# A change to a kernel

A Trainium2 kernel in Tile. Each change is traced through the code before it is run; then its result is given, and at the end why.

## The inputs

From the reference program:

~~~python
kernel_name = 'mk_prb_d1_jaxref_r2_24aaca'
_drawn_inputs = setup_inputs
def setup_inputs(seed: int=0):
    np.random.seed(seed)
    _w = jnp.asarray
    def _L0_attn_setup():
        import jax, jax.numpy as jnp
        import numpy as np
        EMB = 512
        HEADS = 16
        HEAD_DIM = EMB // HEADS
        key = jax.random.key(seed)
        ks = jax.random.split(key, 5)
        B, N = (2, 1024)
        x = jax.random.normal(ks[0], (B, N, EMB), dtype=jnp.float32)
        lim_qkv = 1.0 / np.sqrt(EMB)
        qkv_w = jax.random.uniform(ks[1], (3 * EMB, EMB), minval=-lim_qkv, maxval=lim_qkv, dtype=jnp.float32)
        qkv_b = jax.random.uniform(ks[2], (3 * EMB,), minval=-lim_qkv, maxval=lim_qkv, dtype=jnp.float32)
        proj_w = jax.random.uniform(ks[3], (EMB, EMB), minval=-lim_qkv, maxval=lim_qkv, dtype=jnp.float32)
        proj_b = jax.random.uniform(ks[4], (EMB,), minval=-lim_qkv, maxval=lim_qkv, dtype=jnp.float32)
        return {'x': x, 'qkv_w': qkv_w, 'qkv_b': qkv_b, 'proj_w': proj_w, 'proj_b': proj_b}
    _L0_attn_in = _L0_attn_setup()
    def _L0_ffn_setup():
        import jax, jax.numpy as jnp
        import numpy as np
        TOP_K = 2
        key = jax.random.key(seed)
        ks = jax.random.split(key, 6)
        B, S, D, E = (8, 2048, 512, 8)
        s = 1.0 / np.sqrt(D)
        return {'x': jax.random.normal(ks[0], (B, S, D), dtype=jnp.float32), 'Wr': jax.random.normal(ks[1], (D, E), dtype=jnp.float32) * s, 'br': jnp.zeros((E,), dtype=jnp.float32), 'W1': jax.random.normal(ks[2], (E, D, D), dtype=jnp.float32) * s, 'b1': jnp.zeros((E, D), dtype=jnp.float32), 'W2': jax.random.normal(ks[3], (E, D, D), dtype=jnp.float32) * s, 'b2': jnp.zeros((E, D), dtype=jnp.float32)}
    _L0_ffn_in = _L0_ffn_setup()
    _d = {'L0_attn_x': _L0_attn_in['x'], 'L0_attn_qkv_w': _L0_attn_in['qkv_w'], 'L0_attn_qkv_b': _L0_attn_in['qkv_b'], 'L0_attn_proj_w': _L0_attn_in['proj_w'], 'L0_attn_proj_b': _L0_attn_in['proj_b'], 'L0_ffn_Wr': _L0_ffn_in['Wr'], 'L0_ffn_br': _L0_ffn_in['br'], 'L0_ffn_W1': _L0_ffn_in['W1'], 'L0_ffn_b1': _L0_ffn_in['b1'], 'L0_ffn_W2': _L0_ffn_in['W2'], 'L0_ffn_b2': _L0_ffn_in['b2']}
    _x0 = _d['L0_attn_x']
    _d['L0_attn_x'] = jax.random.normal(jax.random.fold_in(jax.random.key(seed), 1), (4, 2048, 512), dtype=_x0.dtype)
    del _x0
    return _d
def setup_inputs(seed=0):
    import zlib
    import numpy as np
    out = dict(_drawn_inputs(seed))
    spreads = {'L0_ffn_br': (0.0, 0.1), 'L0_ffn_b1': (0.0, 0.1), 'L0_ffn_b2': (0.0, 0.1)}
    factors = {'L0_attn_qkv_w': 3.531, 'L0_attn_qkv_b': 4.175, 'L0_attn_proj_b': 3.037}
    for name, (base, spread) in spreads.items():
        noise = np.random.default_rng([zlib.crc32(name.encode()), seed]).standard_normal(out[name].shape)
        drawn = base * np.exp(spread * noise) if base else spread * noise
        out[name] = jnp.asarray(drawn.astype(out[name].dtype))
    for name, factor in factors.items():
        out[name] = (out[name] * factor).astype(out[name].dtype)
    return out
~~~

## The kernel

This version passes the check below. Lines that stand in the diff are not repeated here, as marked.

~~~python
from contextlib import ExitStack
import concourse.bass as bass
import concourse.tile as tile
from concourse import mybir
from concourse.bass import ds, ts
# ... lines 6 to 11 stand in the diff
AX = mybir.AxisListType
SP = mybir.EngineType.SP
P = 128
HEADS = 16
HD = 32
GH = P // HD
# ... lines 18 to 23 stand in the diff
    tc: tile.TileContext,
    x: bass.AP,
    qkv_wT: bass.AP,
    qkv_bT: bass.AP,
    v_b: bass.AP,
    proj_wT: bass.AP,
    proj_b: bass.AP,
    Wr: bass.AP,
    br: bass.AP,
    W1: bass.AP,
    b1T: bass.AP,
    W2: bass.AP,
    b2: bass.AP,
    out: bass.AP,
):
    nc = tc.nc
    B, N, D = x.shape
    E = Wr.shape[1]
    DC = D // P
    NT = N // P
    NCH = N // CH
# ... lines 45 to 344 stand in the diff
    d = np.asarray(i["L0_attn_proj_b"]).shape[0]
    return {
        "x": i["L0_attn_x"],
        "qkv_wT": np.asarray(i["L0_attn_qkv_w"]).T,
        "qkv_bT": qkv_b.reshape(-1, P).T,
        "v_b": qkv_b[2 * d :].reshape(1, -1),
        "proj_wT": np.asarray(i["L0_attn_proj_w"]).T,
        "proj_b": np.asarray(i["L0_attn_proj_b"]).reshape(1, -1),
        "Wr": i["L0_ffn_Wr"],
        "br": np.asarray(i["L0_ffn_br"]).reshape(1, -1),
        "W1": i["L0_ffn_W1"],
        "b1T": b1.reshape(b1.shape[0], -1, P).transpose(0, 2, 1),
        "W2": i["L0_ffn_W2"],
        "b2": i["L0_ffn_b2"],
    }
def kernel(**inputs):
    import numpy as _np
    import concourse.bacc as _bacc
    import concourse.tile as _tile
    from concourse import mybir as _mybir
    from concourse.bass_utils import run_bass_kernel_spmd as _run
    nc = _bacc.Bacc("TRN2", target_bir_lowering=False, num_devices=1)
    arrays, args = {}, []
    for name, a in _laid_out(inputs).items():
        a = _np.ascontiguousarray(a)
        arrays[f"in_{name}_dram"] = a
        args.append(nc.dram_tensor(f"in_{name}_dram", a.shape, _mybir.dt.from_np(a.dtype), kind="ExternalInput").ap())
    shape = arrays["in_x_dram"].shape
    args.append(nc.dram_tensor("out_0_dram", shape, _mybir.dt.from_np(_np.dtype("float32")), kind="ExternalOutput").ap())
    with _tile.TileContext(nc) as tc:
        block_kernel(tc, *args)
    r = _run(nc, [arrays], core_ids=[0])
    return r.results[0]["out_0_dram"]
~~~

## The check

Each version is built for the chip and then run in the instruction-level simulator with its race detector on. The run must end, and the outputs must be finite and agree with the reference within bounds. A version can fail by a data race, a semaphore race, a deadlock, NaN or inf, wrong values, a read of memory that it has not written, or a refusal by the build. The simulator fills memory that was never written with NaN and refuses most reads of bytes that still belong to an earlier tile. Tile gives a tile its slot at its first write; tiles of one tag take their slots in the order in which the code first writes them, while other ready work may be reordered; a deadlock over slots is found when the kernel is built. The race detector takes semaphore waits and drains, with what follows from them, as order. Queue order serves between TensorE's matmuls and transposes, except in the row-tile case below; on another engine it does not order a compute instruction's write after an earlier compute instruction's read, whatever the distance. It also counts as data races, when nothing orders them, two engines on one PSUM bank and 32-partition quadrant, reads included; two matmuls from different row tiles of one tiling mode into one bank and quadrant; and two Pool instructions in which different Q7 cores both read or both write the same 16 partitions, the cores being counted from each operand's start partition. A wait on an engine's compute instruction covers its earlier compute instructions. Most reads of SBUF or PSUM bytes last written under another tensor's name are refused, padding included.

## Change 1, to the kernel above

~~~diff
--- before.py
+++ after.py
@@ -6,6 +6,7 @@
 from concourse.masks import make_identity
 from concourse._compat import with_exitstack
 F32 = mybir.dt.float32
+BF16 = mybir.dt.bfloat16
 U32 = mybir.dt.uint32
 AF = mybir.ActivationFunctionType
 ALU = mybir.AluOpType
@@ -18,6 +19,108 @@
 TOP_K = 2
 EPS = 1e-5
 CH = 512
+AHEAD = 6
+WARN = 4
+class Plan:
+    def __init__(self, B, DC, NCH, NT, TPC):
+        self.per_group = NCH * NT
+        self.per_seq = DC * self.per_group
+        self.units = B * self.per_seq
+        self.lead = NT + AHEAD
+        self.items = {}
+        self.extra = {}
+        self.uses = []
+        self.first_load = {}
+        slots = list(range(-self.lead, 0)) + list(range(1, self.units, 2))
+        fixed = {}
+        for G in range(1, B * DC):
+            base = (G - 1) * self.per_group
+            b, g = divmod(G, DC)
+            for c in range(NCH):
+                for n, kind in enumerate(("k", "v", "q")):
+                    fixed[base + 2 * (6 + 4 * c + n) + 1] = (kind, b, g, c)
+        for b in range(1, B):
+            q1 = (b - 1) * self.per_seq + self.per_group
+            q2 = q1 + self.per_group
+            for n in range(NT):
+                self.extra.setdefault(q1 + 2 * (16 + n) + 1, []).append(("stats", b, n))
+                self.extra.setdefault(q2 + 2 * (1 + n) + 1, []).append(("normal", b, n))
+                self.extra.setdefault(q2 + 2 * (2 + n) + 1, []).append(("turn", b, n))
+            self.extra.setdefault(q2 + 1, []).append(("root", b, 0))
+            for c in range(NCH):
+                self.first_load[("xf", (b, c))] = self.first_load[("xq", (b, c))] = (
+                    q2 + 2 * (2 + TPC * c + TPC - 1) + 1 + 2
+                )
+        ffn = []
+        for b in range(B):
+            t0 = slots[0] if b == 0 else self.first_load[("xf", (b, 0))] + WARN
+            for c in range(NCH):
+                part = [("w1", b, c, k, f) for k in range(TOP_K) for f in range(DC)]
+                part += [("w2", b, c, k, i) for k in range(TOP_K) for i in range(TPC)]
+                ffn.append((t0, part))
+        proj = []
+        for b in range(B):
+            for qc in range(NCH):
+                if b == B - 1 and qc >= NCH - 2:
+                    continue
+                done = (b + 1) * self.per_seq - self.per_group + NT * (qc + 1) + 14
+                self.first_load[("xl", ("at", b, qc))] = done + 1
+                proj.append((done + 1 + WARN, [("proj", b, qc, i) for i in range(TPC)]))
+        current = []
+        for s in slots:
+            if s in fixed:
+                self.items[s] = [fixed.pop(s)]
+                continue
+            if not current:
+                for queue in (proj, ffn):
+                    if queue and queue[0][0] <= s:
+                        current = queue.pop(0)[1]
+                        break
+            if current:
+                self.items[s] = [current.pop(0)]
+        assert not fixed and not proj and not ffn and not current, (proj, ffn, current)
+        for s in slots:
+            for it in self.items.get(s, []):
+                for tag, key in self.needs(it):
+                    self.uses.append((s, tag, key))
+            for kind, b, n in self.extra.get(s, []):
+                if kind in ("stats", "normal"):
+                    self.uses.append((s, "xl", (kind, b, n // TPC)))
+        self.uses.append((self.units, "wb", ("proj",)))
+        for s, tag, key in self.uses:
+            if tag == "prow":
+                self.first_load[tag, key] = 0
+    @staticmethod
+    def needs(item):
+        kind, b = item[:2]
+        if kind in "kqv":
+            g, c = item[2:]
+            return [("xq", (b, c)), ("w" + kind, g)]
+        if kind == "w1":
+            c, k, f = item[2:]
+            return [("xf", (b, c)), ("w1", (b, k, f))]
+        if kind == "w2":
+            c, k, i = item[2:]
+            return [("wb", ("w2", b, k)), ("row", (b, c, i))]
+        qc, i = item[2:]
+        return [("xl", ("at", b, qc)), ("wb", ("proj",)), ("prow", (b, qc, i))]
+    def loads(self, bufs, start):
+        live, last = {}, {}
+        out = {}
+        for s, tag, key in self.uses:
+            tiles = live.setdefault(tag, [])
+            if key not in [t[0] for t in tiles]:
+                free = start
+                if len(tiles) == bufs[tag]:
+                    free = tiles.pop(0)[1]
+                at = max(free, s - 2 * WARN, start, self.first_load.get((tag, key), start))
+                assert at < s, (s, tag, key, at, free)
+                out.setdefault(at, []).append((s, tag, key))
+                tiles.append([key, s])
+            for t in tiles:
+                if t[0] == key:
+                    t[1] = s
+        return {at: sorted(v, key=lambda e: e[0]) for at, v in out.items()}
 @with_exitstack
 def block_kernel(
     ctx: ExitStack,
@@ -45,300 +148,474 @@
     TPC = CH // P
     SCALE = float(HD) ** -0.5
     PSUM = bass.MemoryType.PSUM
+    plan = Plan(B, DC, NCH, NT, TPC)
+    LEAD = plan.lead
+    ctx.enter_context(tc.manual_schedule())
     const = ctx.enter_context(tc.tile_pool(name="const", bufs=1))
-    expert = ctx.enter_context(tc.tile_pool(name="expert", bufs=1))
-    xnt_pool = ctx.enter_context(tc.tile_pool(name="xnt", bufs=NCH))
-    att_pool = ctx.enter_context(tc.tile_pool(name="att", bufs=DC))
-    work = ctx.enter_context(tc.tile_pool(name="work", bufs=5))
+    kv_pool = ctx.enter_context(tc.tile_pool(name="kv", bufs=2 * NCH))
     p_pool = ctx.enter_context(tc.tile_pool(name="p", bufs=4))
-    rows = ctx.enter_context(tc.tile_pool(name="rows", bufs=3))
-    shifts = ctx.enter_context(tc.tile_pool(name="shifts", bufs=2))
-    small = ctx.enter_context(tc.tile_pool(name="small", bufs=4))
-    ps = ctx.enter_context(tc.tile_pool(name="ps", bufs=3, space=PSUM))
-    ps_acc = ctx.enter_context(tc.tile_pool(name="ps_acc", bufs=1, space=PSUM))
-    def big(name):
-        return ps.tile([P, 2, CH], F32, tag="big", name=name)
+    pair = ctx.enter_context(tc.tile_pool(name="pair", bufs=2))
+    stream = ctx.enter_context(tc.tile_pool(name="stream", bufs=1))
+    small = ctx.enter_context(tc.tile_pool(name="small", bufs=2))
+    ps_s = ctx.enter_context(tc.tile_pool(name="ps_s", bufs=4, space=PSUM))
+    ps_m = ctx.enter_context(tc.tile_pool(name="ps_m", bufs=2, space=PSUM))
+    def bank(name):
+        return ps_s.tile([P, CH], F32, tag="bank", name=name)
+    def rows_of(j):
+        return slice(j * HD, (j + 1) * HD)
+    xn_dram, att_dram, part_dram = {}, {}, {}
+    for b in range(B):
+        for c in range(NCH):
+            xn_dram[b, c] = tc.dram_tile([P, DC, CH], F32, name=f"xn_dram_{b}_{c}")
+            att_dram[b, c] = tc.dram_tile([P, DC, CH], F32, name=f"att_dram_{b}_{c}")
+            for i in range(TPC):
+                part_dram[b, c, i] = tc.dram_tile([P, D], F32, name=f"part_dram_{b}_{c}_{i}")
+    BUFS = {"xq": 1, "xf": 1, "xl": 1, "wk": 1, "wq": 1, "wv": 1, "w1": 4, "wb": 2, "row": 4,
+            "prow": 2}
+    held = {}
+    experts = {}
+    def expert(b, k):
+        if (b, k) not in experts:
+            experts[b, k] = nc.values_load(
+                chosen[b : b + 1, k : k + 1], engines=[SP], min_val=0, max_val=E - 1,
+                skip_runtime_bounds_check_because="max_index gives columns of E scores",
+            )
+        return experts[b, k]
+    def x_rows(b, c):
+        return x[b, ts(c, CH), :].rearrange("(t p) d -> p t d", p=P)
+    def load(tag, key):
+        name = f"{tag}_" + "_".join(str(k) for k in (key if isinstance(key, tuple) else (key,)))
+        shape = {"xq": [P, DC, CH], "xf": [P, DC, CH], "xl": [P, TPC, D], "wb": [P, DC, D],
+                 "row": [P, D], "prow": [P, D]}.get(tag, [P, DC, P])
+        t = stream.tile(shape, F32, tag=tag, name=name, bufs=BUFS[tag])
+        held[tag, key] = t
+        if tag in ("xq", "xf"):
+            nc.sync.dma_start(t, xn_dram[key])
+        elif tag == "xl" and key[0] == "at":
+            nc.sync.dma_start(t, att_dram[key[1:]])
+        elif tag == "xl":
+            nc.sync.dma_start(t, x_rows(*key[1:]))
+        elif tag in ("wq", "wk", "wv"):
+            col = "qkv".index(tag[1]) * D + key * P
+            nc.sync.dma_start(t, qkv_wT.rearrange("(c p) n -> p c n", p=P)[:, :, col : col + P])
+        elif tag == "w1":
+            b, k, f = key
+            src = W1[ds(expert(b, k), 1)].rearrange("o (c p) f -> p (o c) f", p=P)
+            nc.sync.dma_start(t, src[:, :, ts(f, P)])
+        elif tag == "wb" and key[0] == "proj":
+            nc.sync.dma_start(t, proj_wT.rearrange("(c p) n -> p c n", p=P))
+        elif tag == "wb":
+            src = W2[ds(expert(*key[1:]), 1)].rearrange("o (c p) f -> p (o c) f", p=P)
+            nc.sync.dma_start(t, src)
+        elif tag == "row":
+            b, c, i = key
+            nc.sync.dma_start(t, x[b, c * CH + i * P : c * CH + (i + 1) * P, :])
+        else:
+            nc.sync.dma_start(t, part_dram[key])
+        return t
     ident = const.tile([P, P], F32, name="ident")
     make_identity(nc, ident)
-    ones = const.tile([P, P], F32, name="ones")
+    ident_b = const.tile([P, P], BF16, name="ident_b")
+    nc.vector.tensor_copy(ident_b, ident)
+    ones = const.tile([P, HD], F32, name="ones")
     nc.gpsimd.memset(ones, 1.0)
+    ones_b = const.tile([P, P], BF16, name="ones_b")
+    nc.gpsimd.memset(ones_b, 1.0)
     spread = []
     for i in range(2):
-        t = const.tile([P, GH, HD], F32, name=f"spread{i}")
+        t = const.tile([P, TPC, GH, HD], BF16, name=f"spread{i}")
         nc.gpsimd.memset(t, 0.0)
         spread.append(t)
-    first = const.tile([B, D], F32, name="first")
+    first = pair.tile([B, D], F32, tag="att", name="first")
     nc.sync.dma_start(first, x[:, 0, :])
+    x_first = []
+    for c, tag in enumerate(("xl", "xf", "h", "h")):
+        t = stream.tile([P, TPC, D], F32, tag=tag, name=f"x_0_{c}", bufs=2 if tag == "h" else 1)
+        x_first.append(t)
+    nc.sync.dma_start(x_first[0], x_rows(0, 0))
     wr_sb = const.tile([P, DC, E], F32, name="wr_sb")
     nc.sync.dma_start(wr_sb, Wr.rearrange("(c p) e -> p c e", p=P))
     br_sb = const.tile([B, E], F32, name="br_sb")
     nc.sync.dma_start(br_sb, br.to_broadcast([B, E]))
-    def load_x(b, c):
-        t = work.tile([P, TPC, D], F32, tag="work", name=f"x_{b}_{c}")
-        nc.sync.dma_start(t, x[b, ts(c, CH), :].rearrange("(t p) d -> p t d", p=P))
-        return t
-    x_chunks = {(0, 0): load_x(0, 0)}
-    wqkv = const.tile([P, DC, 3 * D], F32, name="wqkv")
-    wqkv_src = qkv_wT.rearrange("(c p) n -> p c n", p=P)
-    for i in range(3):
-        nc.sync.dma_start(wqkv[:, :, ts(i, D)], wqkv_src[:, :, ts(i, D)])
     bqkv = const.tile([P, 3 * DC], F32, name="bqkv")
     nc.sync.dma_start(bqkv, qkv_bT)
     bv_bc = const.tile([P, D], F32, name="bv_bc")
+    for tag in ("wk", "wq"):
+        load(tag, 0)
+    nc.sync.dma_start(x_first[1], x_rows(0, 1))
+    load("wv", 0)
     nc.sync.dma_start(bv_bc, v_b.to_broadcast([P, D]))
-    pb_bc = const.tile([P, D], F32, name="pb_bc")
-    nc.sync.dma_start(pb_bc, proj_b.to_broadcast([P, D]))
-    wproj = const.tile([P, DC, D], F32, name="wproj")
-    nc.sync.dma_start(wproj, proj_wT.rearrange("(c p) n -> p c n", p=P))
-    nc.gpsimd.tensor_scalar(wproj, wproj, 2.0, None, ALU.mult)
-    def layernorm(t, n, name):
+    for c in range(2, NCH):
+        nc.sync.dma_start(x_first[c], x_rows(0, c))
+    def stats(mv, n, t):
+        st = small.tile([P, 6], F32, tag="st", name="st")
         np_ = t.shape[0]
-        mv = small.tile([P, TPC, 2], F32, tag="mv", name=f"mv_{name}")
-        for i in range(n):
-            st = small.tile([P, 6], F32, tag="st", name=f"st_{name}_{i}")
-            nc.vector.bn_stats(st[:np_], t[:, i, :])
-            nc.vector.bn_aggr(mv[:np_, i, :], st[:np_])
-        sd = small.tile([P, TPC], F32, tag="sd", name=f"sd_{name}")
-        nc.vector.tensor_scalar(sd[:np_, :n], mv[:np_, :n, 1], EPS, None, ALU.add)
-        nc.scalar.activation(sd[:np_, :n], sd[:np_, :n], AF.Sqrt)
-        nc.vector.reciprocal(sd[:np_, :n], sd[:np_, :n])
-        for i in range(n):
-            nc.vector.tensor_scalar(
-                t[:, i, :], t[:, i, :], mv[:np_, i, 0:1], sd[:np_, i : i + 1],
-                ALU.subtract, ALU.mult,
-            )
-    layernorm(first.rearrange("p (o d) -> p o d", o=1), 1, "first")
-    pt = big("first_ps")
+        nc.vector.bn_stats(st[:np_], t)
+        nc.vector.bn_aggr(mv[:np_, n, :], st[:np_])
+    def root(mv, sd, nb, a, z, np_=P):
+        nc.vector.tensor_scalar(sd[:np_, a:z], mv[:np_, a:z, 1], EPS, None, ALU.add)
+        nc.scalar.activation(sd[:np_, a:z], sd[:np_, a:z], AF.Sqrt)
+        nc.vector.reciprocal(sd[:np_, a:z], sd[:np_, a:z])
+        nc.gpsimd.tensor_tensor(nb[:np_, a:z], mv[:np_, a:z, 0], sd[:np_, a:z], ALU.mult)
+        nc.gpsimd.tensor_scalar(nb[:np_, a:z], nb[:np_, a:z], -1.0, None, ALU.mult)
+    def normal(t, sd, nb, n):
+        np_ = t.shape[0]
+        nc.scalar.activation(
+            t, t, AF.Identity, bias=nb[:np_, n : n + 1], scale=sd[:np_, n : n + 1]
+        )
+    def stat_tiles(b):
+        return [
+            small.tile([P, NT] + s, F32, tag=t, name=f"{t}_{b}")
+            for t, s in (("mv", [2]), ("sd", []), ("nb", []))
+        ]
+    def turn(dst, t, i, name):
+        pt = bank(f"xt_{name}")
+        for d in range(DC):
+            nc.tensor.transpose(pt[:, ts(d, P)], t[:, ts(d, P)], ident)
+        nc.vector.tensor_copy(dst[:, :, ts(i, P)], pt.rearrange("p (d t) -> p d t", d=DC))
+    mv, sd, nb = stat_tiles("first")
+    stats(mv, 0, first)
+    root(mv, sd, nb, 0, 1, B)
+    normal(first, sd, nb, 0)
+    pt = bank("first_ps")
     for c in range(DC):
-        nc.tensor.transpose(pt[:, 0, c * B : (c + 1) * B], first[:, ts(c, P)], ident[:B, :B])
+        nc.tensor.transpose(pt[:, c * B : (c + 1) * B], first[:, ts(c, P)], ident[:B, :B])
     firstT = const.tile([P, DC, B], F32, name="firstT")
-    nc.vector.tensor_copy(firstT.rearrange("p c b -> p (c b)"), pt[:, 0, : DC * B])
-    sc = big("route_ps")
+    nc.vector.tensor_copy(firstT.rearrange("p c b -> p (c b)"), pt[:, : DC * B])
+    sc = bank("route_ps")
     for c in range(DC):
         nc.tensor.matmul(
-            sc[:B, 0, :E], firstT[:, c, :], wr_sb[:, c, :], start=(c == 0), stop=(c == DC - 1)
+            sc[:B, :E], firstT[:, c, :], wr_sb[:, c, :], start=(c == 0), stop=(c == DC - 1)
         )
     scores = const.tile([B, E], F32, name="scores")
-    nc.vector.tensor_tensor(scores, sc[:B, 0, :E], br_sb, ALU.add)
+    nc.vector.tensor_tensor(scores, sc[:B, :E], br_sb, ALU.add)
     best = const.tile([B, 8], F32, name="best")
     chosen = const.tile([B, 8], U32, name="chosen")
     nc.vector.max(best, scores)
     nc.vector.max_index(chosen, best, scores)
-    def load_experts(b):
-        w1s, w2s, b1s, b2s = [], [], [], []
-        for k in range(TOP_K):
-            e = nc.values_load(
-                chosen[b : b + 1, k : k + 1], engines=[SP], min_val=0, max_val=E - 1,
-                skip_runtime_bounds_check_because="max_index gives columns of E scores",
-            )
-            w1 = expert.tile([P, DC, D], F32, tag=f"w1_{k}", name=f"w1_{b}_{k}")
-            nc.sync.dma_start(
-                w1, W1[ds(e, 1)].rearrange("o (c p) f -> p (o c) f", p=P)
-            )
-            bb1 = expert.tile([P, DC], F32, tag=f"b1_{k}", name=f"b1_{b}_{k}")
-            nc.sync.dma_start(bb1, b1T[ds(e, 1)].rearrange("o p c -> p (o c)"))
-            w2 = expert.tile([P, DC, D], F32, tag=f"w2_{k}", name=f"w2_{b}_{k}")
-            nc.sync.dma_start(
-                w2, W2[ds(e, 1)].rearrange("o (c p) f -> p (o c) f", p=P)
-            )
-            bb2 = rows.tile([P, D], F32, tag="row", name=f"b2_{b}_{k}")
-            nc.sync.dma_start(bb2, b2[ds(e, 1), :].to_broadcast([P, D]))
-            w1s.append(w1)
-            w2s.append(w2)
-            b1s.append(bb1)
-            b2s.append(bb2)
-        bias = expert.tile([P, D], F32, tag="bias", name=f"bias_{b}")
-        nc.vector.tensor_tensor(bias, b2s[0], b2s[1], ALU.add)
-        nc.vector.scalar_tensor_tensor(bias, bias, 0.5, pb_bc, ALU.mult, ALU.add)
-        return w1s, w2s, b1s, bias
-    def phase_a(b, c):
-        t = x_chunks.pop((b, c), None)
-        if t is None:
-            t = load_x(b, c)
-        layernorm(t, TPC, f"{b}_{c}")
-        xnT = xnt_pool.tile([P, DC, CH], F32, tag="xnT", name=f"xnT_{b}_{c}")
-        for i in range(TPC):
-            pt = big(f"xt_{b}_{c}_{i}")
-            for d in range(DC):
-                nc.tensor.transpose(pt[:, 0, ts(d, P)], t[:, i, ts(d, P)], ident)
-            nc.any.tensor_copy(
-                xnT[:, :, ts(i, P)], pt[:, 0, :].rearrange("p (d t) -> p d t", d=DC)
-            )
-        return xnT
-    def project_qk(b, g, xnT, which):
-        t = work.tile([P, N], F32, tag="work", name=f"{'qk'[which]}T_{b}_{g}")
-        col = which * D + g * P
-        for cc in range(NCH // 2):
-            pp = big(f"{'qk'[which]}ps_{b}_{g}_{cc}")
-            for h in range(2):
+    kT, qT, vs = {}, {}, {}
+    hT, bias, b1s = {}, {}, {}
+    def with_bias(dst, src, col, on_dve):
+        if on_dve:
+            nc.vector.tensor_scalar(dst, src, col, None, ALU.add)
+        else:
+            nc.scalar.activation(dst, src, AF.Identity, bias=col)
+    def qkv(kind, b, g, c, xn, w, on_dve=False):
+        pp = bank(f"{kind}ps_{b}_{g}_{c}")
+        if kind == "v":
+            t = kv_pool.tile([P, TPC, P], F32, tag="v", name=f"v_{b}_{g}_{c}")
+            for i in range(TPC):
                 for d in range(DC):
                     nc.tensor.matmul(
-                        pp[:, h, :], wqkv[:, d, col : col + P], xnT[2 * cc + h][:, d, :],
-                        start=(d == 0), stop=(d == DC - 1),
-                    )
-            nc.vector.tensor_scalar(
-                t[:, ts(cc, 2 * CH)], pp.rearrange("p h n -> p (h n)"),
-                bqkv[:, which * DC + g : which * DC + g + 1], None, ALU.add,
-            )
-        return t
-    def project_v(b, g, xnT):
-        t = work.tile([P, NT, P], F32, tag="work", name=f"v_{b}_{g}")
-        col = 2 * D + g * P
-        for cc in range(NT // 8):
-            pp = big(f"vps_{b}_{g}_{cc}")
-            for i in range(8):
-                kt = 8 * cc + i
-                for d in range(DC):
-                    nc.tensor.matmul(
-                        pp[:, i // TPC, ts(i % TPC, P)],
-                        xnT[kt // TPC][:, d, ts(kt % TPC, P)], wqkv[:, d, col : col + P],
+                        pp[:, ts(i, P)], xn[:, d, ts(i, P)], w[:, d, :],
                         start=(d == 0), stop=(d == DC - 1),
                     )
             nc.vector.tensor_tensor(
-                t[:, ts(cc, 8), :], pp.rearrange("p h (t n) -> p (h t) n", t=TPC),
-                bv_bc[:, ts(g, P)].rearrange("p (o n) -> p o n", o=1).to_broadcast([P, 8, P]),
+                t, pp.rearrange("p (t n) -> p t n", t=TPC),
+                bv_bc[:, ts(g, P)].rearrange("p (o n) -> p o n", o=1).to_broadcast([P, TPC, P]),
                 ALU.add,
             )
-        return t
-    class RowMax:
-        def __init__(self, b, g, qc, qT, kT):
-            self.name, self.qc, self.qT, self.kT = f"{b}_{g}_{qc}", qc, qT, kT
-            self.negm = shifts.tile([P, CH], F32, tag="negm", name=f"negm_{self.name}")
-            self.ready = None
-        def unit(self, u):
-            self.flush()
-            i, kc = divmod(u, NCH)
-            if kc == 0:
-                self.mx = small.tile([P, GH, NCH], F32, tag="mx", name=f"mx_{self.name}_{i}")
-            pp = [big(f"m{h}_{self.name}_{u}") for h in range(2)]
+            vs[b, g, c] = t
+            return
+        t = kv_pool.tile([P, CH], F32, tag=kind, name=f"{kind}T_{b}_{g}_{c}",
+                         bufs=2 * NCH if kind == "k" else NCH + 2)
+        for d in range(DC):
+            nc.tensor.matmul(pp, w[:, d, :], xn[:, d, :], start=(d == 0), stop=(d == DC - 1))
+        col = "qkv".index(kind) * DC + g
+        with_bias(t, pp, bqkv[:, col : col + 1], on_dve)
+        (kT if kind == "k" else qT)[b, g, c] = t
+    def dense(item, U, on_dve):
+        kind, b = item[:2]
+        tiles = [held[n] for n in plan.needs(item)]
+        if kind in "kqv":
+            qkv(kind, *item[1:], *tiles, on_dve=on_dve)
+        elif kind == "w1":
+            c, k, f = item[2:]
+            xn, w = tiles
+            if f == 0:
+                hT[k] = stream.tile([P, DC, CH], F32, tag="h", name=f"h_{b}_{c}_{k}", bufs=2)
+            pp = bank(f"hps_{b}_{c}_{k}_{f}")
+            for d in range(DC):
+                nc.tensor.matmul(pp, w[:, d, :], xn[:, d, :], start=(d == 0), stop=(d == DC - 1))
+            with_bias(hT[k][:, f, :], pp, b1s[b, k][:, f : f + 1], on_dve)
+            if f == DC - 1:
+                at = U + 2 if U > 0 or U == -1 else U + 1
+                curves[at] = hT[k]
+        elif kind == "w2":
+            c, k, i = item[2:]
+            w, row = tiles
+            pp = bank(f"ops_{b}_{c}_{k}_{i}")
+            for f in range(DC):
+                nc.tensor.matmul(
+                    pp, hT[k][:, f, ts(i, P)], w[:, f, :], start=(f == 0), stop=(f == DC - 1)
+                )
+            nc.vector.scalar_tensor_tensor(row, pp, 0.5, row, ALU.mult, ALU.add)
+            if k == TOP_K - 1:
+                later(U + 2, lambda: nc.sync.dma_start(part_dram[b, c, i], row))
+        else:
+            qc, i = item[2:]
+            at, w, row = tiles
+            pp = bank(f"prps_{b}_{qc}_{i}")
+            for g in range(DC):
+                nc.tensor.matmul(
+                    pp, at[:, g, ts(i, P)], w[:, g, :], start=(g == 0), stop=(g == DC - 1)
+                )
+            finish(b, qc, i, pp, row, U)
+    def finish(b, qc, i, pp, row, U):
+        tok = qc * CH + i * P
+        nc.vector.tensor_tensor(row, pp, row, ALU.add)
+        later(U + 2, lambda: nc.sync.dma_start(out[b, tok : tok + P, :], row))
+    def load_bias(b):
+        t = small.tile([P, D], F32, tag="bias", name=f"bias_{b}")
+        other = stream.tile([P, D], F32, tag="prow", name=f"b2_{b}", bufs=BUFS["prow"])
+        pb = stream.tile([P, D], F32, tag="prow", name=f"pb_{b}", bufs=BUFS["prow"])
+        nc.sync.dma_start(t, b2[ds(expert(b, 0), 1), :].to_broadcast([P, D]))
+        nc.sync.dma_start(other, b2[ds(expert(b, 1), 1), :].to_broadcast([P, D]))
+        nc.sync.dma_start(pb, proj_b.to_broadcast([P, D]))
+        for k in range(TOP_K):
+            b1s[b, k] = small.tile([P, DC], F32, tag=f"b1_{k}", name=f"b1_{b}_{k}")
+            nc.sync.dma_start(b1s[b, k], b1T[ds(expert(b, k), 1)].rearrange("o p c -> p (o c)"))
+        bias[b] = t
+        return t, other, pb
+    def sum_bias(t, other, pb):
+        nc.gpsimd.tensor_tensor(t, t, other, ALU.add)
+        nc.gpsimd.tensor_scalar(t, t, 0.5, None, ALU.mult)
+        nc.gpsimd.tensor_tensor(t, t, pb, ALU.add)
+    mv, sd, nb = stat_tiles(0)
+    for c in range(NCH):
+        t = x_first[c]
+        for i in range(TPC):
+            stats(mv, c * TPC + i, t[:, i, :])
+        root(mv, sd, nb, c * TPC, (c + 1) * TPC)
+        xn = stream.tile([P, DC, CH], F32, tag="xs" if c % 2 == 0 else "xq", name=f"xnT_0_{c}")
+        for i in range(TPC):
+            normal(t[:, i, :], sd, nb, c * TPC + i)
+            turn(xn, t[:, i, :], i, f"0_{c}_{i}")
+        nc.sync.dma_start(xn_dram[0, c], xn)
+        for kind in "kqv":
+            qkv(kind, 0, 0, c, xn, held["w" + kind, 0])
+    def place(u):
+        rest, kt = divmod(u, NT)
+        rest, qc = divmod(rest, NCH)
+        return (*divmod(rest, DC), qc, kt)
+    mx, negm, sacc, psums, sums, pT = {}, {}, {}, {}, {}, {}
+    curves, waiting, ends = {}, {}, []
+    def later(u, do):
+        waiting.setdefault(u, []).append(do)
+    def score_max(u, pair_of, tiles):
+        b, g, qc, n = place(u)
+        i, kc = divmod(n, NCH)
+        h = pair_of
+        if n == 0 and (b, g, qc) not in mx:
+            mx[b, g, qc] = small.tile([P, GH, TPC, NCH], F32, tag="mx", name=f"mx_{b}_{g}_{qc}")
+        t = ps_m.tile([P, 2, CH], F32, tag="m", name=f"m{h}_{u}")
+        for j in (2 * h, 2 * h + 1):
+            r = rows_of(j)
+            nc.tensor.matmul(
+                t[:, j % 2, :], qT[b, g, qc][r, ts(i, P)], kT[b, g, kc][r, :],
+                start=True, stop=True,
+            )
+        tiles.append((mx[b, g, qc][:, 2 * h : 2 * h + 2, i, kc], t))
+    def shift(u, heads, tiles):
+        b, g, qc, kt = place(u)
+        for j in heads:
+            tiles[j] = bank(f"s{j}_{u}")
+            r = rows_of(j)
+            nc.tensor.matmul(
+                tiles[j], ones_b[r, :], negm[b, g, qc][r, :], start=True, stop=False
+            )
+    def score(u, heads, tiles):
+        b, g, qc, kt = place(u)
+        for j in heads:
+            r = rows_of(j)
+            nc.tensor.matmul(
+                tiles[j], kT[b, g, kt // TPC][r, ts(kt % TPC, P)], qT[b, g, qc][r, :],
+                start=False, stop=True,
+            )
+    def weigh(u):
+        b, g, qc, kt = place(u)
+        acc = bank(f"acc_{u}")
+        for n in range(2):
             for j in range(GH):
-                r = slice(j * HD, (j + 1) * HD)
+                r = rows_of(j)
                 nc.tensor.matmul(
-                    pp[j // 2][:, j % 2, :],
-                    self.qT[r, self.qc * CH + i * P : self.qc * CH + (i + 1) * P],
-                    self.kT[r, ts(kc, CH)], start=True, stop=True,
+                    acc[r, :], vs[b, g, (kt + n) // TPC][:, (kt + n) % TPC, r],
+                    pT[u + n][:, j, :], start=(n == 0), stop=(n == 1),
                 )
+        if kt == 0:
+            sacc[b, g, qc] = pair.tile([P, CH], F32, tag="sacc", name=f"sacc_{b}_{g}_{qc}")
+            nc.vector.tensor_copy(sacc[b, g, qc], acc)
+        else:
+            t = sacc[b, g, qc]
+            nc.vector.tensor_tensor(t, acc, t, ALU.add)
+    def add_weights(u):
+        b, g, qc, kt = place(u)
+        if kt == 0:
+            return
+        if kt == 1:
+            psums[b, g, qc] = pair.tile([P, GH, CH], F32, tag="psum", name=f"psum_{b}_{g}_{qc}")
+            nc.gpsimd.tensor_tensor(psums[b, g, qc], pT[u - 1], pT[u], ALU.add)
+        else:
+            nc.gpsimd.tensor_tensor(psums[b, g, qc], psums[b, g, qc], pT[u], ALU.add)
+    def add_keys(where, ps):
+        for j in range(GH):
+            nc.tensor.matmul(
+                ps[rows_of(j), :], ones, psums[where][:, j, :], start=True, stop=True
+            )
+        sums[where] = pair.tile([P, CH], F32, tag="sums", name="sums_%d_%d_%d" % where, bufs=1)
+        nc.scalar.activation(sums[where], ps, AF.Identity)
+    def split(where, n):
+        neg = small.tile([P, GH, TPC], F32, tag="neg", name="neg_%d_%d_%d" % where)
+        nc.vector.tensor_reduce(neg, mx[where], AX.X, ALU.min)
+        def rest():
+            s = spread[n % 2].rearrange("p i j d -> p j i d")
+            for part in range(3):
+                nc.gpsimd.tensor_copy(s[:, :, :, part], neg)
+                if part < 2:
+                    nc.gpsimd.tensor_tensor(neg, neg, s[:, :, :, part], ALU.subtract)
+        return rest
+    def turn_maxima(where, n):
+        negm[where] = small.tile([P, CH], BF16, tag="negm", name="negm_%d_%d_%d" % where)
+        pt = ps_s.tile([P, CH], BF16, tag="bank", name="mt_%d_%d_%d" % where)
+        for i in range(TPC):
+            nc.tensor.transpose(
+                pt[:, ts(i, P)], spread[n % 2][:, i].rearrange("p j d -> p (j d)"), ident_b
+            )
+        nc.vector.tensor_copy(negm[where], pt)
+    att = {}
+    def divide(where):
+        att[where] = pair.tile([P, CH], F32, tag="att", name="att_%d_%d_%d" % where)
+        nc.gpsimd.tensor_tensor(att[where], sacc[where], sums[where], ALU.mult)
+    loads = plan.loads(BUFS, -LEAD - 1)
+    norms = {}
+    for s, tag, key in loads.get(-LEAD - 1, []):
+        load(tag, key)
+    sum_bias(*load_bias(0))
+    row_ready = {}
+    for U in range(-LEAD, plan.units):
+        second = U >= 0
+        first_pass = U + LEAD if U + LEAD < plan.units else None
+        chunk, kt = divmod(U, NT)
+        b, g, qc, _ = place(U) if second else (0, 0, 0, 0)
+        maxima, tiles = [], {}
+        if second and first_pass is not None:
             for h in range(2):
-                nc.vector.tensor_reduce(
-                    self.mx[:, 2 * h : 2 * h + 2, kc], pp[h], AX.X, ALU.max, negate=True
+                heads = (2 * h, 2 * h + 1)
+                shift(U, heads, tiles)
+                score_max(first_pass, 1 - h, maxima)
+                score(U, heads, tiles)
+        elif second:
+            shift(U, range(GH), tiles)
+            score(U, range(GH), tiles)
+        else:
+            for h in range(2):
+                score_max(first_pass, 1 - h, maxima)
+        if second:
+            pT[U] = p_pool.tile([P, GH, CH], F32, tag="p", name=f"p_{U}")
+            for j in range(GH):
+                nc.scalar.activation(pT[U][:, j, :], tiles[j], AF.Exp, scale=SCALE)
+        curve = curves.pop(U, None)
+        if curve is not None:
+            flat = curve.rearrange("p f n -> p (f n)")
+            nc.scalar.activation(flat, flat, AF.Gelu)
+        for dst, t in maxima:
+            nc.vector.tensor_reduce(dst, t, AX.X, ALU.max, negate=True)
+        last = U + LEAD
+        if first_pass is not None and last % NT == NT - 1:
+            where, n = place(last)[:3], last // NT
+            rest = split(where, n)
+            mark = U
+            pending = (rest, where, n, mark)
+        if last % NT == 0 and 0 < last <= plan.units:
+            pending[0]()
+        before = place(U - NT)[:3] if U >= NT else None
+        if before is not None and kt in (5, 7, 9, 11):
+            q = ts((kt - 5) // 2, P)
+            nc.vector.reciprocal(sums[before][:, q], sums[before][:, q])
+        if before is not None and kt == 12:
+            divide(before)
+            later(U + 2, lambda w=before: nc.sync.dma_start(
+                att_dram[w[0], w[2]][:, w[1], :], att[w]))
+        for t, key in row_ready.pop(U, []):
+            nc.gpsimd.tensor_tensor(t, t, bias[key[0]], ALU.add)
+        if second:
+            add_weights(U)
+        if second and U % 2 == 0:
+            if U >= 2:
+                weigh(U - 2)
+            if kt == 4 and before is not None:
+                add_keys(before, bank("keys_%d_%d_%d" % before))
+        for step, sb, n in plan.extra.get(U, []):
+            if step == "stats":
+                if n == 0:
+                    norms[sb] = stat_tiles(sb)
+                stats(norms[sb][0], n, held["xl", ("stats", sb, n // TPC)][:, n % TPC, :])
+            elif step == "root":
+                root(*norms[sb], 0, NT)
+            elif step == "normal":
+                normal(held["xl", ("normal", sb, n // TPC)][:, n % TPC, :], *norms[sb][1:], n)
+            else:
+                c, i = divmod(n, TPC)
+                if i == 0:
+                    xs = stream.tile([P, DC, CH], F32, tag="xs", name=f"xnT_{sb}_{c}")
+                turn(xs, held["xl", ("normal", sb, c)][:, i, :], i, f"{sb}_{n}")
+                if i == TPC - 1:
+                    later(U + 1, lambda sb=sb, c=c, xs=xs: nc.sync.dma_start(xn_dram[sb, c], xs))
+        if last % NT == 3 and NT < last <= plan.units + 3:
+            turn_maxima(*pending[1:3])
+        for item in plan.items.get(U, []):
+            dense(item, U, curve is not None)
+        for do in waiting.pop(U, []):
+            do()
+        for s, tag, key in loads.get(U, []):
+            t = load(tag, key)
+            if tag == "row":
+                row_ready.setdefault(U + 4, []).append((t, key))
+        if g == 2 and qc == 0 and kt == 0 and second and b + 1 < B:
+            new_bias = load_bias(b + 1)
+        if g == 2 and qc == 0 and kt == 5 and second and b + 1 < B:
+            sum_bias(*new_bias)
+        for n, c in ((16, NCH - 1), (1, NCH - 2)):
+            if U == plan.units - n:
+                tags = ("xf", "xs") if c == NCH - 1 else ("xl", "xq")
+                t, rows = (
+                    stream.tile([P, TPC, D], F32, tag=tag, name=f"end_{tag}") for tag in tags
                 )
-            if kc == NCH - 1:
-                s = spread[i % 2]
-                nc.vector.tensor_reduce(s[:, :, 0], self.mx, AX.X, ALU.min)
-                self.ready = (i, s)
-        def flush(self):
-            if self.ready is None:
-                return
-            i, s = self.ready
-            self.ready = None
-            pt = big(f"mt_{self.name}_{i}")
-            nc.tensor.transpose(pt[:, 0, :P], s.rearrange("p j d -> p (j d)"), ident)
-            nc.vector.tensor_copy(self.negm[:, ts(i, P)], pt[:, 0, :P])
-    def attend(b, g, qc, qT, kT, v, negm, attT, ahead):
-        acc = ps_acc.tile([P, 2, CH], F32, tag="acc", name=f"acc_{b}_{g}_{qc}")
-        def weigh(kt, pT):
-            for half in range(2):
-                for j in range(GH):
-                    r = slice(j * HD, (j + 1) * HD)
-                    nc.tensor.matmul(
-                        acc[r, half, :], ones[:, :HD] if half else v[:, kt, r],
-                        pT[j // 2][:, j % 2, :], start=(kt == 0), stop=(kt == NT - 1),
-                    )
-        before = None
-        for kt in range(NT):
-            sp = [big(f"s{h}_{b}_{g}_{qc}_{kt}") for h in range(2)]
-            for shift in range(2):
-                for j in range(GH):
-                    r = slice(j * HD, (j + 1) * HD)
-                    nc.tensor.matmul(
-                        sp[j // 2][:, j % 2, :],
-                        ones[r, :] if shift else kT[r, ts(kt, P)],
-                        negm[r, :] if shift else qT[r, ts(qc, CH)],
-                        start=not shift, stop=bool(shift),
-                    )
-            pT = []
-            for h in range(2):
-                t = p_pool.tile([P, 2, CH], F32, tag="p", name=f"p{h}_{b}_{g}_{qc}_{kt}")
-                nc.scalar.activation(t, sp[h], AF.Exp, scale=SCALE)
-                pT.append(t)
-            if ahead is not None:
-                ahead.unit(kt)
-            if before is not None:
-                weigh(*before)
-            before = (kt, pT)
-        weigh(*before)
-        if ahead is not None:
-            ahead.flush()
-        rec = shifts.tile([P, CH], F32, tag="rec", name=f"rec_{b}_{g}_{qc}", bufs=1)
-        nc.vector.reciprocal(rec, acc[:, 1, :])
-        nc.vector.tensor_tensor(attT[:, ts(qc, CH)], acc[:, 0, :], rec, ALU.mult)
-    def phase_d(b, c, xnT, attT, w):
-        w1s, w2s, b1s, bias = w
-        hT = []
-        for k in range(TOP_K):
-            t = work.tile([P, DC, CH], F32, tag="work", name=f"h_{b}_{c}_{k}")
-            for fp in range(DC // 2):
-                pp = big(f"hps_{b}_{c}_{k}_{fp}")
-                for h in range(2):
-                    f = 2 * fp + h
-                    for d in range(DC):
-                        nc.tensor.matmul(
-                            pp[:, h, :], w1s[k][:, d, ts(f, P)], xnT[:, d, :],
-                            start=(d == 0), stop=(d == DC - 1),
-                        )
-                    nc.scalar.activation(
-                        t[:, f, :], pp[:, h, :], AF.Gelu, bias=b1s[k][:, f : f + 1]
-                    )
-            hT.append(t)
-        for i in range(TPC):
-            tok = c * CH + i * P
-            row = rows.tile([P, D], F32, tag="row", name=f"row_{b}_{c}_{i}")
-            nc.sync.dma_start(row, x[b, tok : tok + P, :])
-            nc.gpsimd.tensor_tensor(row, row, bias, ALU.add)
-            if i % 2 == 0:
-                pp = big(f"ops_{b}_{c}_{i}")
-            terms = [(attT[g][:, tok : tok + P], wproj[:, g, :]) for g in range(DC)]
-            terms += [
-                (hT[k][:, f, ts(i, P)], w2s[k][:, f, :]) for k in range(TOP_K) for f in range(DC)
-            ]
-            for n, (lhsT, rhs) in enumerate(terms):
-                nc.tensor.matmul(
-                    pp[:, i % 2, :], lhsT, rhs, start=(n == 0), stop=(n == len(terms) - 1)
-                )
-            nc.vector.scalar_tensor_tensor(
-                row, pp[:, i % 2, :], 0.5, row, ALU.mult, ALU.add
-            )
-            nc.sync.dma_start(out[b, tok : tok + P, :], row)
-    xnT = [phase_a(0, c) for c in range(NCH)]
-    for b in range(B):
-        w = load_experts(b)
-        attT = []
-        qT, kT = (project_qk(b, 0, xnT, i) for i in range(2))
-        ahead = RowMax(b, 0, 0, qT, kT)
-        for u in range(NT):
-            ahead.unit(u)
-        ahead.flush()
+                for i in range(TPC):
+                    nc.sync.dma_start(rows[:, i, :], part_dram[B - 1, c, i])
+                n = DC - 1 if c == NCH - 1 else DC
+                nc.sync.dma_start(t[:, :n, :], att_dram[B - 1, c][:, :n, :])
+                ends += [t, rows]
+    U = plan.units
+    weigh(U - 2)
+    where = place(U - 1)[:3]
+    w = held["wb", ("proj",)]
+    for i in range(TPC):
+        pp = bank(f"last2_{i}")
         for g in range(DC):
-            v = project_v(b, g, xnT)
-            attT.append(att_pool.tile([P, N], F32, tag="attT", name=f"attT_{b}_{g}"))
-            nxt = (None, None)
-            for qc in range(NCH):
-                now = ahead
-                if qc < NCH - 1:
-                    ahead = RowMax(b, g, qc + 1, qT, kT)
-                elif g < DC - 1:
-                    nxt = tuple(project_qk(b, g + 1, xnT, i) for i in range(2))
-                    ahead = RowMax(b, g + 1, 0, *nxt)
-                else:
-                    ahead = None
-                attend(b, g, qc, qT, kT, v, now.negm, attT[g], ahead)
-            qT, kT = nxt
-        later = []
-        for c in range(NCH):
-            phase_d(b, c, xnT[c], attT, w)
-            if b < B - 1:
-                later.append(phase_a(b + 1, c))
-        xnT = later
+            nc.tensor.matmul(
+                pp, ends[2][:, g, ts(i, P)], w[:, g, :], start=(g == 0), stop=(g == DC - 1)
+            )
+        finish(B - 1, NCH - 2, i, pp, ends[3][:, i, :], U)
+    keys = ps_m.tile([P, 2, CH], F32, tag="m", name="keys_last")
+    add_keys(where, keys[:, 0, :])
+    tail = []
+    for i in range(TPC):
+        pp = bank(f"last1_{i}")
+        for g in range(DC - 1):
+            nc.tensor.matmul(pp, ends[0][:, g, ts(i, P)], w[:, g, :], start=(g == 0), stop=False)
+        tail.append(pp)
+    for i in range(TPC):
+        nc.vector.reciprocal(sums[where][:, ts(i, P)], sums[where][:, ts(i, P)])
+    divide(where)
+    for i in range(TPC):
+        nc.tensor.matmul(
+            tail[i], att[where][:, ts(i, P)], w[:, DC - 1, :], start=False, stop=True
+        )
+        finish(B - 1, NCH - 1, i, tail[i], ends[1][:, i, :], U)
+    for u in sorted(waiting):
+        for do in waiting[u]:
+            do()
 def _laid_out(i):
     import numpy as np
     qkv_b, b1 = np.asarray(i["L0_attn_qkv_b"]), np.asarray(i["L0_ffn_b1"])
~~~

### Trace

1. Diff, in order.
   - A `BF16` name and the pure-Python `Plan` are added. `Plan` sets step numbers, loads and buffer reuse.
   - `manual_schedule()`, new pools and DRAM tiles `xn_dram`, `att_dram`, `part_dram` are added. PSUM becomes `ps_s` (4 x 1 bank) and `ps_m` (2 x 2 banks).
   - `load`, stats/normal/turn, `qkv`, `dense`, `finish`, `load_bias` become helpers.
   - The row maximum is split into three bf16 parts, turned by the PE, and added by a bf16 matmul ahead of the fp32 score matmul.
   - Softmax sums go through GpSimd `psums` and one `add_keys`.
   - The main loop runs U from -22 to 1023, followed by a tail.
   Constants: B=4, DC=NCH=TPC=4, NT=16, per_group 64, per_seq 256, units 1024, lead 22.

2. SBUF bytes per partition.
   - const: 512+256+128+256+2048+128+32+48+2048+64+96 = 5616.
   - kv: k 8x2048, q 6x2048, v 8x2048 = 45056. p: 4x8192 = 32768.
   - pair: 4096+4096+16384+2048 = 26624.
   - stream: xq, xf, xl, xs 32768; wk/wq/wv 6144; w1 8192; wb 16384; row 8192; prow 4096; h 16384 = 92160.
   - small: 48+256+128+128+4096+64+512+128+2048 = 7408.
   The sum is 209632. The Trainium skill's SBUF page gives about 208 KiB usable, so about 3,100 bytes remain. PSUM is 4+4 = 8 banks. It fits, narrowly.

3. Do the row tiles collide in PSUM? `shift` and `score` use row tile j into `tiles[j]`, one bank each. `score_max` writes `t[:, j % 2, :]`, one bank per j. `weigh` uses K=128 and column quadrants `acc[r, :]`, as `add_keys` does. No two row tiles share a bank. `start=True` clears only its own bank and quadrants. For `acc[r, :]` the pair n=0, n=1 opens at n=0 for all four quadrants and closes at n=1, which is independent per quadrant.

4. Is the shift right and on time? `mx` holds negated maxima and `split` takes their minimum, so `neg` = -max. Three bf16 parts go to columns 0..2 of zeroed `spread`, each remainder being formed in fp32. After the transpose, 32 rows of ones sum them to -max. The transpose is bf16 to bf16 with 128-wide even runs at aligned starts, the safe form on the PSUM page of the Trainium skill. For chunk n, `split` comes at U=16n-7, `rest` at 16n-6, `turn_maxima` at 16n-3, use at 16n. n=0: -7, -6, -3, 0. n=63: 1001, 1002, 1005 (last=1027, allowed by `<= plan.units + 3`), 1008. `negm` with two slots covers this.

5. Are q, k, v ready? Group G's k chunk 3 is made at base+37, and the first pass needs it at base+42. q chunks are made at base+17, 25, 33, 41. With six slots, the write at 33 needs old q0 (last read base+15) and the one at 41 needs old q1 (base+31). k and v have eight slots and the older group is finished. This holds.

6. Weights and sums: at even U, `weigh(U - 2)` reads `pT[U-2]`, `pT[U-1]` while `pT[U]` exists, three of four slots. The last pair of a chunk is weighed at kt=0 of the next, keys are summed at kt=4, reciprocals run at 5, 7, 9, 11, the divide at 12, the store at 14. `done` in `Plan` is exactly that kt=14, and xl loads at `done + 1`. DRAM is written first.

7. DRAM `xn_dram`: the last turn of chunk c is at q2+8c+11, the store at +12, `first_load` +13. `part_dram`: b=0 has 22 lead slots and finishes near step 131, before the proj loads near 223. b=1 has about 169 slots from 145 to 483, less some 57 fixed and 16 proj, leaving 96 for 64 items. b=2 and b=3 have the same shape. No unwritten DRAM is read.

8. Gelu: f=3 at U puts the curve at U+2 (U+1 in the lead, and -1 goes to 1). It runs before `dense` in that step, so w2 sees it. `row` gets its bias four steps after loading; loads are at s-8, so at s-4. The earliest is s=-14, loaded at -22, not at the unregistered -23.

9. Can a slot reuse close a cycle? `prow` has two slots: item i=2 at s0+4 is loaded at the end of step s0, since `at = max(free, s - 2 * WARN, ...)` gives s0. The old row's store is `later(U + 2, ...)`, traced at s0+2. So the load is traced before the store that frees its slot, both on SP. If SP work kept strict code order over slots this would never resolve.

10. The same test on `xl`: normal chunk c+1 is loaded at q2+8c+9, while `turn` of n=4c+3 still reads the old tile at q2+8c+11; only "stats" and "normal" are recorded as uses. The old turn precedes the new `normal` in that step. As dataflow, the load needs the turn, the turn needs the old normal, and nothing older needs the new load. In step 9 likewise, the store needs only the row addition, which needs the older row. No dataflow cycle exists. First writes of each tag stay in code order, and the store or turn is other ready work that may go ahead. What `manual_schedule` forbids is not printed, so this remains the open risk.

11. Other `prow` users: `load_bias` at step b*256+128 takes both slots. Projections of b-1 become ready by b*256+19 and, with one ffn part and the fixed items ahead, end near +71. Nothing loaded there is still awaiting use. `row` store at s+2 precedes its reuse, which loads at least seven steps later.

12. Tail: at 1008 `xf` and `xs` are free, groups 0..2 of chunk 3 are stored, and only `:n` with n=3 is read. At 1023 chunk 2 group 3 has been stored at 1022. `tail` holds four banks, and `keys_last` uses `ps_m`, so no fifth bank is needed. Arithmetic: x + bias + 0.5 of both experts + projection, as before.

13. Engines: GpSimd touches only SBUF (such as `spread`, `psums`, `sacc`, `sums`, `nb`). PSUM is evacuated by DVE or ACT. Each DVE op has at most one PSUM input. All of these are legal.

14. Weighing: no stale read, wrong index or PSUM clash was found. The riskiest accesses are the early loads of `prow` and `xl`. They close because their dependencies are acyclic and ready work may move ahead of a load waiting on a slot; a strict code order would instead make a build deadlock. A pass is the likelier forecast.

Verdict before the run: it passes the check (chance of passing: 63 in 100).

### Result

The version deadlocked.

~~~text
DeadlockException: Deadlock detected!
Tile prow_0_0_2_10732 (needed by I-10733, InstDMACopy from kernel.py::214) is waiting for a slot of tag 'prow' of pool 'stream' (bufs=2); all of that tag's slots are held by prow_0_0_0_10432, prow_0_0_1_10504.
Tile m1_281_10918 (needed by I-10919, InstMatmult from kernel.py::414) is waiting for a slot of tag 'm' of pool 'ps_m' (bufs=2); all of that tag's slots are held by m0_280_10890, m1_280_10881.
If the tiles on a line above must be live at the same time, raise bufs= for their tag or give some of them another tag.
  line 651, in kernel: with _tile.TileContext(nc) as tc:
~~~

## Trying a fix

Step 9 found this. With items at 253, 255 and 257, `prow_0_0_2` loads in step 253 on SP, ahead of the `prow_0_0_0` store in step 255. Its missing row stops `m0_280` and `m1_280` from draining, which starves `m1_281`. The planner must release stored rows two steps later.

~~~diff
--- before.py
+++ after.py
@@ -113,5 +113,5 @@
                 free = start
                 if len(tiles) == bufs[tag]:
-                    free = tiles.pop(0)[1]
+                    free = tiles.pop(0)[1] + (2 if tag in ("row", "prow") else 0)
                 at = max(free, s - 2 * WARN, start, self.first_load.get((tag, key), start))
                 assert at < s, (s, tag, key, at, free)
~~~

Waiting stores are traced before loads in a step, so `prow_0_0_2` now follows the freeing store at 255 and still precedes its use at 257. Two items back is always at least four steps, so `assert at < s` holds. The `row` loads do not move, and space is unchanged. The `xl` reuse of step 10 crosses engines and already went by at step 137. The unseen later steps, the tail and the value and race checks remain the risk. Chance of passing: 76 in 100.

The patched version passed the check.

The run confirms the cure for the check; the patched version was not run on a chip. The patch cures the fault by tracing the freeing store first. It gives up two steps of load lead where `prow` is slot-bound. The `row` half moves no load and was not tested alone, so nothing shows that it is needed. Recording `t[1] = s + 2` for stored tags would mend the same place.

## Why change 1 failed

Under `tc.manual_schedule()` code order on an engine's queue counts as an edge, so a load must be traced after whatever frees its slot on that queue. The rule rests on that call and on the passing run, which changed only the step at which loads are traced; the message names no queue. Before the change no such call was made, and `phase_d` wrote each row's `out` store ahead of the next row's load.

On a chip. The build stops while the instructions are being ordered, so no program exists and nothing reaches a chip.

The trace in hindsight. Step 9 found the exact place and stated that strict code order "would never resolve". Step 10 then dismissed it by asking only for a dataflow cycle and assuming that the store might overtake the blocked load. The printed `ctx.enter_context(tc.manual_schedule())`, together with a `Plan` that fixes the step of each load, item and extra step by hand, showed that the written order was meant to stand.

Step 10's treatment of `xl` closes for the wrong reason. The blocked load sits on SP, while the transposes that release the old tile are on TensorE and do not stand behind it. The patched version keeps that pattern. Step 14 repeats the error by ranking the deadlock below a pass.

Step 2's byte total recounts correctly. Step 7 miscounts without harm: 67 fixed items, not some 57, fall between steps 145 and 483, which still leaves room for the 64. The first projection's rows load from step 245, since 223 is only the earliest step allowed for its `xl`. Two more numbers are off without harm. In step 5 the first pass starts at base+42 but first reads k chunk 3 at base+45, and in step 11 the plan ends the projections of b-1 at b*256+51, not near +71.

To carry over. Where a change introduces `manual_schedule` and hand-planned loads, compare for each tag the trace position of a reloading DMA with that of the last access to the old tile. If that access is later on the same engine queue, or waits through other engines for work written after the load on that queue, and no other slot of the tag can come free, the slot is never freed.
